# A change to a kernel

A Trainium2 kernel in raw Bass. Each change is traced through the code before it is run; then its result is given, and at the end why.

## The inputs

The reference program's inputs, by name, type and shape:

~~~text
x: float32 [8, 256, 512]
ctx_2048: float32 [8, 256, 512]
mask_BxSx4224_bf0: bool [8, 256, 1056]
mask_1xSxS2_ff0: float32 [1, 256, 256]
L0_xattn_wq: float32 [512, 512]
L0_xattn_wk: float32 [512, 512]
L0_xattn_wv: float32 [512, 512]
L0_xattn_wo: float32 [512, 512]
L0_ffn_gate_w: float32 [2048, 512]
L0_ffn_gate_b: float32 [2048]
L0_ffn_val_w: float32 [2048, 512]
L0_ffn_val_b: float32 [2048]
L0_ffn_out_w: float32 [512, 2048]
L0_ffn_out_b: float32 [512]
L1_xattn_Wq: float32 [512, 2048]
L1_xattn_bq: float32 [2048]
L1_xattn_Wk: float32 [512, 512]
L1_xattn_bk: float32 [512]
L1_xattn_Wv: float32 [512, 512]
L1_xattn_bv: float32 [512]
L1_xattn_Wo: float32 [2048, 512]
L1_xattn_qn_w: float32 [128]
L1_xattn_kn_w: float32 [128]
L1_ffn_router_w: float32 [8, 512]
L1_ffn_gate_w: float32 [8, 512, 352]
L1_ffn_up_w: float32 [8, 512, 352]
L1_ffn_down_w: float32 [8, 352, 512]
L1_ffn_s_gate_w: float32 [512, 704]
L1_ffn_s_gate_b: float32 [704]
L1_ffn_s_up_w: float32 [512, 704]
L1_ffn_s_up_b: float32 [704]
L1_ffn_s_down_w: float32 [704, 512]
L1_ffn_s_down_b: float32 [512]
~~~

## The kernel

This version passes the check below. Parts that the changes do not touch are left out, as marked.

~~~python
import math
from contextlib import ExitStack
import concourse.bass as bass
from concourse import mybir
ALU = mybir.AluOpType
ACT = mybir.ActivationFunctionType
AX = mybir.AxisListType
F32 = mybir.dt.float32
F32R = mybir.dt.float32r
BF16 = mybir.dt.bfloat16
U32 = mybir.dt.uint32
P = 128
# ... lines 13 to 22 left out
class Phase(ExitStack):
# ... lines 24 to 26 left out
    def semaphore(self, name):
# ... lines 28 to 32 left out
    def start(self):
        engines = (self.nc.gpsimd, self.nc.vector, self.nc.scalar, self.nc.tensor, self.nc.sync)
        for n, s in enumerate(self.semaphores if self.first else ()):
# ... lines 36 to 79 left out
class First:
    def __init__(self, wq, K, V, xT, mask, bq, bqg, ahead):
        self.wq, self.K, self.V, self.xT, self.mask, self.bq, self.bqg = wq, K, V, xT, mask, bq, bqg
# ... lines 83 to 118 left out
def attention0(nc, banks, X, eps, ident, ones, low, mid, high, keep, kv, x_dram, ctx_dram, ctxT_dram, w_dram, B, S, ahead,
               wk1_dram, wv1_dram, f_dram, gb_dram):
    T = B * S // P
    QT = S // P
# ... lines 123 to 129 left out
    with Phase(nc) as ctx:
        def sem(name):
            return ctx.semaphore("a0_" + name)
# ... lines 133 to 140 left out
        probs = [r.take(f"a0_probs{j}", [P, 2 * S]) for j, r in enumerate((mid, high))]
# ... lines 142 to 146 left out
        sb = lambda name, shape: high.take("a0_" + name, shape)
# ... lines 148 to 260 left out
        def _(act):
# ... lines 262 to 294 left out
            def turn(i, more):
# ... lines 296 to 302 left out
                for t in range(QT):
                    act.wait_ge(s_nmax, i * QT + t + 1)
                    act.activation(probs[t][:], bank[t][:], ACT.Exp, bias=nmax[:, t:t + 1],
# ... lines 306 to 456 left out
        def _(pe):
# ... lines 458 to 484 left out
            def turn(i, more):
# ... lines 486 to 520 left out
                else:
                    pe.wait_ge(s_asum, 1)
                    pe.matmul(tot[:, 0:N], ones[:], keep.asums[:], start=True, stop=True).then_inc(s_tot, 1)
# ... lines 524 to 540 left out
def keys_values_ternary(nc, banks, X, eps, ident, ahead, keep, kv, prep, stored, W, rstd, f_dram, bias_dram, ctxT_dram, bk_dram,
                        bv_dram, qn_dram, kn_dram, k_dram, v_dram, B, S, G):
    T = B * S // P
    QT = S // P
# ... lines 545 to 551 left out
    with Phase(nc) as ctx:
        def sem(name):
            return ctx.semaphore("kv_" + name)
        mem = Region(nc, keep.base)
        kst, vst = mem.take("kv_kst", [P, 2, G, S]), mem.take("kv_vst", [P, 2, QT, D])
        kf = [mem.take(f"kv_kf{j}", [P, G, HD]) for j in range(2)]
        ksq = [mem.take(f"kv_ksq{j}", [P, G, HD]) for j in range(2)]
# ... lines 559 to 566 left out
        sb = lambda name, shape: mem.take("kv_" + name, shape)
        bv = sb("bv", [P, D])
        qn, kn, wn, eps_rms = (sb(n, [P, 1]) for n in ("qn", "kn", "wn", "eps_rms"))
        ksum, krms, rk = (sb(n, [P, T, G]) for n in ("ksum", "krms", "rk"))
# ... lines 571 to 574 left out
        s_const, s_small, s_wn = sem("constants"), sem("small_loaded"), sem("norm_weight")
# ... lines 576 to 622 left out
        def _(pool):
# ... lines 624 to 633 left out
            pool.memset(eps_rms[:], RMS_EPS).then_inc(s_const, 1)
# ... lines 635 to 645 left out
        def _(act):
# ... lines 647 to 653 left out
            def squares(t):
                act.wait_ge(s_kf, t + 1)
                after(act, s_kt, max(t - 1, 0))
                act.activation(ksq[t % 2][:], kf[t % 2][:], ACT.Square).then_inc(s_ksq, 1)
            def root(t):
                act.wait_ge(s_ksum, t + 1)
                act.activation(krms[:, t, :], ksum[:, t, :], ACT.Sqrt, bias=eps_rms[:], scale=1.0 / HD).then_inc(s_krms, 1)
            def keys_out(t):
# ... lines 662 to 665 left out
                act.activation(kst[:, b % 2, :, t % QT * P:(t % QT + 1) * P],
                               ktb[t % 2][:].rearrange("p (g s) -> p g s", g=G), ACT.Copy, scale=wn[:]).then_inc(s_kev, 1)
            def scaled(n):
                act.wait_ge(s_ring[n % RING], n // RING * 16 + 16)
                w = n // NCH
                act.activation(ring[n % RING][:], ring[n % RING][:], ACT.Identity, bias=magic[:],
                               scale=rgamma[:, w:w + 1]).then_inc(s_sc, 1)
            def round_x(t):
                act.wait_ge(s_sx, 1)
                act.activation(prep.xn[:, t, :], prep.xn[:, t, :], ACT.Identity, bias=magic[:],
                               scale=prep.sx[:, t:t + 1]).then_inc(s_xr, 1)
            context_hi(READY)
            act.wait_ge(s_const, 1)
            for t in range(T):
# ... lines 680 to 684 left out
                if t == 0:
                    act.wait_ge(s_mv, QT)
                    act.activation(std[:], mv[:, :, 1], ACT.Sqrt, bias=eps[:]).then_inc(s_std, 1)
# ... lines 688 to 698 left out
        def _(dve):
# ... lines 700 to 706 left out
            def normed(t):
# ... lines 708 to 710 left out
                dve.tensor_tensor(ksq[t % 2][:], kf[t % 2][:], rk[:, t, :].unsqueeze(2).broadcast_to([P, G, HD]),
# ... lines 712 to 725 left out
            def last_statistics():
                for t in range(T - QT, T):
                    dve.bn_stats(stats[:, t - T + QT, :], X[:, t, :]).then_inc(s_stats, 1)
                for j, t in enumerate(range(T - QT, T)):
# ... lines 730 to 788 left out
        @block.tensor
        def _(pe):
            def keys(t):
                after(pe, s_clo, t + 1 - READY)
                after(pe, s_kf, max(t - 1, 0))
                for k in range(KD):
                    last = matmul3(pe, kb[t % 2][:], part(cT[t % 3], slice(None), k), part(wk, slice(None), k), k == 0,
                                   k == KD - 1)
                last.then_inc(s_k, 1)
            def transposed(t):
                pe.wait_ge(s_kn, t + 1)
                after(pe, s_kev, max(t - 1, 0))
                for g in range(G):
                    last = pe.transpose(ktb[t % 2][:, g * P:(g + 1) * P], ksq[t % 2][:, g, :], ident[:])
                last.then_inc(s_kt, 1)
            def values(t):
                after(pe, s_vf, max(t - 1, 0))
                for k in range(KD):
                    last = matmul3(pe, vb[t % 2][:], part(cT[t % 3], slice(None), k), part(wv, slice(None), k), k == 0,
                                   k == KD - 1)
                last.then_inc(s_v, 1)
            for t in range(T - 1):
                keys(t)
                if t >= 2:
                    transposed(t - 2)
                if t < T - 2:
                    values(t)
            keys(T - 1)
            transposed(T - 3)
            values(T - 2)
            values(T - 1)
            transposed(T - 2)
            transposed(T - 1)
def ffn0_attention1(nc, banks, X, eps, ident, ones, limit, W, keep, prep, stored, rstd, x1T_dram, ahead, first, wq1,
                    wq_dram, wo_dram, mask_dram, bq_dram, k_dram, v_dram, last, last_drams, B, S, G):
    T = B * S // P
    H = W[0].shape[2]
    NH = H // 512
    KH = H // P
    GT = 4
    GROUPS = [(t, t + GT) for t in range(0, T, GT)]
    READY = 2
    XS = 2 * GT
    HALF = H // 2
    NR = 6
    QT = S // P
    NB = 2
    C = NB * S
    NC = B // NB
    HG = 4
    CT = C // P
    U = NC * HG
    HD = P
    RMS_EPS = 1e-6
    wg, wv, fwo = W
    group = lambda t: next(g for g, (a, b) in enumerate(GROUPS) if a <= t < b)
    with Phase(nc) as ctx:
        def sem(name):
            return ctx.semaphore("f0_" + name)
        def sema(name):
            return ctx.semaphore("a1_" + name)
        mem, over = Region(nc, prep.end), Region(nc, keep.area)
        bv, xn, xq, bo, rT = prep.bv, prep.xn, prep.xq, prep.bo, prep.rT
        ax, qx, sx, sg, sv, rg, r6, rrest = (prep.ax, prep.qx, prep.sx, prep.sg, prep.sv, prep.rg, prep.r6, prep.rrest)
        gamma, gb6, mv, identb, magic = keep.gamma, keep.gb6, keep.mv, keep.identb, keep.magic
        h = [mem.take(f"f0_h{j}", [P, H]) for j in range(2)]
        hqT = [mem.take(f"f0_hqT{j}", [P, KH, P], BF16) for j in range(2)]
        x1T = [mem.pair(f"f0_x1T{j}", [P, KD, P]) for j in range(2)]
        x1n = [mem.take(f"f0_x1n{j}", [P, D]) for j in range(2)]
        hq = mem.take("f0_hq", [P, H], BF16)
        sc = [over.take(f"a1_scores{j}", [P, CT, S]) for j in range(2)]
        q = [over.pair(f"a1_q{j}", [P, C]) for j in range(2)]
        sq = [over.take(f"a1_sq{j}", [P, C]) for j in range(2)]
        K = [first.K, over.pair("a1_K", [P, C])]
        V = [first.V, over.pair("a1_V", [P, CT, HD])]
        over = Region(nc, prep.end)
        oT = over.pair("a1_oT", [P, HG, C])
        pT = [over.pair(f"a1_pT{b}", [P, QT, S]) for b in range(NB)]
        wo = over.pair("a1_wo", [P, HG, D])
        assert over.offset == mem.offset
# ... lines 869 to 875 stand in the diff
        sb = lambda name, shape, dt=F32: mem.take("f0_" + name, shape, dt)
        gs = [sb(f"gs{j}", [P, 512]) for j in range(2)]
        xqT = [sb(f"xqT{j}", [P, KD, P], BF16) for j in range(3)]
        vv = [sb(f"vv{j}", [P, 512]) for j in range(2)]
        ahalf = sb("ahalf", [P, T, 2])
        ah, qh, sh, so = (sb(n, [P, T]) for n in ("ah", "qh", "sh", "so"))
        mhalf = sb("mhalf", [P, 1])
        stats1, mv1 = sb("stats1", [P, T, 6]), sb("mv1", [P, T, 2])
        ve1, rstd1, nmr1 = (sb(n, [P, T]) for n in ("ve1", "rstd1", "nmr1"))
        assert mem.offset <= limit
        wq = [first.wq, wq1]
        wraw, xT, mask, bq = ahead.raw, first.xT, first.mask, first.bq
        gb, vb, x1b, fob, xb = banks[0:2], banks[2:4], banks[5], banks[6], banks[7][:].bitcast(BF16)
        qb, scb, ptb, ob, ssb = banks[0:2], banks[2:4], banks[4:6], banks[6], banks[7]
        s_id = sem("constants")
        s_xn, s_ax, s_qx, s_sx, s_sg, s_rg, s_rp = (sem(n) for n in (
            "xn", "absmax_x", "step_x", "scale_x", "product_scales", "gate_rscale", "gate_rscale_parts"))
        s_xr, s_xq, s_xT, s_rT, s_xTc, s_bo = (sem(n) for n in (
            "x_rounded", "xq", "xqT_product", "rT_product", "xqT_copied", "out_bias_added"))
        s_g, s_gs, s_v, s_vv, s_h = (sem(n) for n in ("gate", "silu", "val", "val_biased", "h"))
        s_half, s_ah, s_qh, s_sh, s_so, s_hr, s_hq = (sem(n) for n in (
            "absmax_half", "absmax_h", "step_h", "scale_h", "out_scale", "h_rounded", "hq"))
        s_st1, s_mv1, s_ve1, s_rstd1, s_nmr1, s_x1n, s_x1T, s_x1hi, s_x1lo = (sem(n) for n in (
            "next_stats", "next_mean_var", "next_var_eps", "next_rstd", "next_shift", "next_xn", "next_xT", "next_xT_hi",
            "next_xT_lo"))
        s_x1st = [sem(f"next_xT{j}_stored") for j in range(2)]
        s_raw, s_fhi, s_flo = sem("next_loaded"), sem("next_w_hi"), sem("next_w_lo")
        s_chunk = [sem(f"next_chunk{c}_loaded") for c in range(2)]
        s_hT, s_fout, s_fadded = sem("hqT_transposed"), sem("out"), sem("added")
        s_const, s_bqg = sema("constants"), sema("group_bias")
        s_wload = ctx.queue_semaphore("a1_w_loaded")
        s_wqhi, s_wqlo, s_wohi, s_wolo = sema("wq_hi"), sema("wq_lo"), sema("wo_hi"), sema("wo_lo")
        s_kraw, s_vraw = (ctx.queue_semaphore(f"a1_{n}_loaded") for n in "KV")
# ... lines 909 to 915 stand in the diff
        s_lstats, s_lmv, s_lve, s_lhalf = sema("last_stats"), sema("last_mean_var"), sema("last_var_eps"), sema("halves")
        ctx.start()
        block = ctx.enter_context(nc.Block())
        @block.sync
        def _(sp):
            def chunk(c):
                for n, x in enumerate((xT[c].hi, xT[c].lo)):
                    sp.dma_start(f32(x[:]), x1T_dram[n][:, :, c * C:(c + 1) * C]).then_inc(s_chunk[c], 16)
            def hidden_transposed(t):
                sp.wait_ge(s_hq, t + 1)
                if t >= 2:
                    sp.wait_ge(s_fout, t - 1)
                sp.dma_start_transpose(hqT[t % 2][:], hq[:]).then_inc(s_hT, 16)
            def next_stored(t):
                cols = slice(t * P, (t + 1) * P)
                sp.wait_ge(s_x1lo, t + 1)
                sp.dma_start(x1T_dram[0][:, :, cols], f32(x1T[t % 2].hi[:])).then_inc(s_x1st[t % 2], 16)
                sp.dma_start(x1T_dram[1][:, :, cols], f32(x1T[t % 2].lo[:])).then_inc(s_x1st[t % 2], 16)
            def keys_values(n):
                g, c = n // NC, n % NC
                if n > 1:
                    sp.wait_ge(s_klo, n - 1)
                sp.dma_start(first.Kraw.rearrange("p (a n) -> p a n", a=1),
                             k_dram[:, g:g + 1, c * C:(c + 1) * C]).then_inc(s_kraw, 16)
                if n > 1:
                    sp.wait_ge(s_vlo, n - 1)
                sp.dma_start(first.Vraw, v_dram[:, c * CT:(c + 1) * CT, g * HD:(g + 1) * HD]).then_inc(s_vraw, 16)
            sp.dma_start(ahead.raw[:], wq_dram[:, :, 0:D]).then_inc(s_raw, 16)
            sp.dma_start(first.mask[:], mask_dram).then_inc(s_raw, 16)
            sp.dma_start(first.bq[:], bq_dram).then_inc(s_raw, 16)
            for s in stored:
                sp.wait_ge(s, B // 2 * 32)
            sp.dma_start(first.Kraw.rearrange("p (a n) -> p a n", a=1), k_dram[:, 0:1, 0:C]).then_inc(s_raw, 16)
            sp.dma_start(first.Vraw, v_dram[:, 0:C // P, 0:P]).then_inc(s_raw, 16)
            for t in range(T):
                if t == T - 1:
                    sp.wait_ge(s_v, T * NH)
                    for j in range(2):
                        sp.wait_ge(s_x1st[j], CT // 2 * 32)
                    chunk(0)
                hidden_transposed(t)
                if t >= 4:
                    next_stored(t - 4)
            for j in range(2):
                sp.wait_ge(s_x1st[j], CT * 32)
            chunk(1)
            sp.wait_ge(s_flo, len(first.splits))
            keys_values(1)
            for t in range(T - 4, T):
                next_stored(t)
            for j in range(2):
                sp.wait_ge(s_x1st[j], T // 2 * 32)
            gw, uw, rw_dram, sdb_dram, gb_dram, ub_dram = last_drams
            sp.dma_start(last.rw[:], rw_dram).then_inc(last.small_loaded, 16)
            sp.dma_start(last.sdb[:], sdb_dram.partition_broadcast(P)).then_inc(last.small_loaded, 16)
            sp.dma_start(last.gbias[:], gb_dram).then_inc(last.small_loaded, 16)
            sp.dma_start(last.ubias[:], ub_dram).then_inc(last.small_loaded, 16)
            sp.dma_start(last.g[:], gw).then_inc(last.weights_loaded, 16)
            sp.dma_start(last.u[:], uw).then_inc(last.weights_loaded, 16)
            for n in range(G * NC):
                if n and n + 1 < G * NC:
                    keys_values(n + 1)
                if n + 2 < G * NC:
                    c = (n + 2) % NC
                    sp.wait_ge(fq.mm, (n + 1) * HG)
                    for m, x in enumerate((xT[n % 2].hi, xT[n % 2].lo)):
                        sp.dma_start(f32(x[:]), x1T_dram[m][:, :, c * C:(c + 1) * C]).then_inc(s_xc[n % 2], 16)
        @block.gpsimd
        def _(pool):
            pool.memset(mhalf[:], -0.5).then_inc(s_id, 1)
            pool.wait_ge(s_id, 1)
            def next_rstd(t):
                c = slice(t, t + 1)
                pool.wait_ge(s_mv1, t + 1)
# ... lines 990 to 995 stand in the diff
            def wq_lo(g):
                pool.wait_ge(s_wqhi, g)
                pool.tensor_tensor(wq[g % 2].lo[:], wraw[:], f32(wq[g % 2].hi[:]), ALU.subtract).then_inc(s_wqlo, 1)
                pool.wait_ge(s_wqlo, g)
                pool.dma_start(wraw[:], wo_dram[:, g * HG:(g + 1) * HG, :]).then_inc(s_wload, 16)
            def wo_lo(g):
                pool.wait_ge(s_wohi, g + 1)
                pool.tensor_tensor(wo.lo[:], wraw[:], f32(wo.hi[:]), ALU.subtract).then_inc(s_wolo, 1)
                if g + 1 < G:
                    pool.wait_ge(s_wolo, g + 1)
                    pool.dma_start(wraw[:], wq_dram[:, :, (g + 1) * HG * HD:(g + 2) * HG * HD]).then_inc(s_wload, 16)
            def keys_lo(n):
                pool.wait_ge(s_khi, n)
                pool.tensor_tensor(K[n % 2].lo[:], first.Kraw, f32(K[n % 2].hi[:]), ALU.subtract).then_inc(s_klo, 1)
            def values_lo(n):
# ... lines 1011 to 1018 stand in the diff
                    u = n * NH + j
                    pool.wait_ge(s_vv, u + 1)
                    pool.wait_ge(s_gs, u + 1)
                    if n >= 2:
                        pool.wait_ge(s_hq, n - 1)
                    pool.tensor_tensor(h[n % 2][:, j * 512:(j + 1) * 512], vv[u % 2][:], gs[u % 2][:],
                                       ALU.mult).then_inc(s_h, 1)
                after(pool, s_xn, n + 1 - GT)
                pool.tensor_tensor(X[:, n, :], X[:, n, :], bo[:], ALU.add).then_inc(s_bo, 1)
                if n >= 3:
                    next_rstd(n - 3)
                if n == 1:
                    for k, (pair, raw) in enumerate(first.splits):
                        pool.wait_ge(s_fhi, k + 1)
                        pool.tensor_tensor(pair.lo[:], raw, f32(pair.hi[:]), ALU.subtract).then_inc(s_flo, 1)
            pool.wait_ge(s_flo, len(first.splits))
# ... lines 1035 to 1044 stand in the diff
                    wo_lo(g)
                if i == U // 2 and g + 1 < G:
                    wq_lo(g + 1)
                if n + 1 < G * NC:
                    if i % HG == 0:
                        keys_lo(n + 1)
                    if i % HG == 1:
                        values_lo(n + 1)
            pool.wait_ge(s_lve, 1)
            pool.tensor_tensor(last.rstd[:, 0:T - CT], last.ve[:, 0:T - CT], last.mhalf[:, 0:T - CT], ALU.pow)
        @block.scalar
        def _(act):
            def round_x(t):
                after(act, s_sx, group(t))
                row = xn[:, t % XS, :]
                act.activation(row, row, ACT.Identity, bias=magic[:], scale=sx[:, t:t + 1]).then_inc(s_xr, 1)
            def xT_copy(t):
                if t >= 3:
                    act.wait_ge(s_v, (t - 2) * NH)
                act.wait_ge(s_rT, t + 1)
                act.activation(rT[t % 3][0:NR, :], xb[0:NR, D:D + P], ACT.Copy)
                act.activation(xqT[t % 3][:], xb[:, 0:D].rearrange("p (k s) -> p k s", k=KD), ACT.Copy).then_inc(s_xTc, 1)
            def silu(t, j):
                u = t * NH + j
                act.wait_ge(s_g, u + 1)
                after(act, s_h, max(u - 1, 0))
                act.activation(gs[u % 2][:], gb[u % 2][:], ACT.Silu, scale=sg[:, t:t + 1]).then_inc(s_gs, 1)
            def round_h(t):
                act.wait_ge(s_sh, t + 1)
                act.activation(h[t % 2][:], h[t % 2][:], ACT.Identity, bias=magic[:], scale=sh[:, t:t + 1]).then_inc(s_hr, 1)
            def next_norm(t):
                act.wait_ge(s_nmr1, t + 1)
                after(act, s_x1T, max(t - 1, 0))
                act.activation(x1n[t % 2][:], X[:, t, :], ACT.Identity, bias=nmr1[:, t:t + 1],
                               scale=rstd1[:, t:t + 1]).then_inc(s_x1n, 1)
            def next_hi(t):
                act.wait_ge(s_x1T, t + 1)
                after(act, s_x1st[t % 2], t // 2 * 32)
                act.activation(x1T[t % 2].hi[:], x1b[:].rearrange("p (k s) -> p k s", k=KD), ACT.Copy).then_inc(s_x1hi, 1)
            def wq_hi(g):
                act.wait_ge(s_wload, g * 32)
                after(act, fq.mm, (g - 1) * U)
                after(act, fq.lo, (g - 1) * U)
                act.activation(wq[g % 2].hi[:], wraw[:], ACT.Copy).then_inc(s_wqhi, 1)
                act.activation(bqg[g % 2][:], bq[:, g * HG:(g + 1) * HG], ACT.Copy).then_inc(s_bqg, 1)
            def wo_hi(g):
                act.wait_ge(s_wload, g * 32 + 16)
                for s in s_x1st if g == 0 else ():
                    act.wait_ge(s, T // 2 * 32)
                after(act, s_out, g * NC * CT)
                act.activation(wo.hi[:], wraw[:], ACT.Copy).then_inc(s_wohi, 1)
            def keys_hi(n):
                act.wait_ge(s_kraw, n * 16)
                after(act, s_sc, (n - 1) * HG)
                act.activation(K[n % 2].hi[:], first.Kraw, ACT.Copy).then_inc(s_khi, 1)
            def values_hi(n):
                act.wait_ge(s_vraw, n * 16)
                after(act, fo.mm, (n - 1) * HG)
                act.activation(V[n % 2].hi[:], first.Vraw, ACT.Copy).then_inc(s_vhi, 1)
            def queries(u, g, i, begin=False):
                act.wait_ge(fq.mm, u + 1)
                if not begin:
                    act.wait_ge(s_ssq, u - 1)
# ... lines 1108 to 1114 stand in the diff
                    act.wait_ge(s_nmax, u * NB + t // QT + 1)
                    row = sc[i % 2][:, t, :]
                    act.activation(row, row, ACT.Exp, bias=nmax[:, i % 2, t:t + 1],
                                   accum_out=den[:, i % 2, t:t + 1]).then_inc(s_exp, 1)
            def transposed(u):
                for b in range(NB):
                    act.wait_ge(ft.mm, u * NB + b + 1)
                    act.activation(pT[b].hi[:], ptb[b][:].rearrange("p (k s) -> p k s", k=QT), ACT.Copy).then_inc(ft.hi, 1)
            def output(u, n, i):
                act.wait_ge(fo.mm, u + 1)
                if i % HG == 0:
                    after(act, s_out, n * CT)
                act.activation(oT.hi[:, i % HG, :], ob[:], ACT.Copy).then_inc(fo.hi, 1)
            xT_copy(0)
            xT_copy(1)
            for n in range(T):
                silu(n, 0)
                if n >= 1:
                    round_h(n - 1)
                silu(n, 1)
                if n >= 5:
                    next_hi(n - 5)
                if n + 2 < T:
                    round_x(n + 2)
                silu(n, 2)
                silu(n, 3)
                if n >= 4:
                    next_norm(n - 4)
                if n + 2 < T:
                    xT_copy(n + 2)
                if n == 1:
                    act.wait_ge(s_raw, 80)
                    for pair, raw in first.splits:
                        act.activation(pair.hi[:], raw, ACT.Copy).then_inc(s_fhi, 1)
                    act.activation(first.bqg[:], first.bq[:, 0:first.bqg.shape[1]], ACT.Copy)
            round_h(T - 1)
            next_hi(T - 5)
            next_norm(T - 4)
            queries(0, 0, 0, True)
            next_hi(T - 4)
            next_norm(T - 3)
            queries(1, 0, 1, True)
            next_hi(T - 3)
            exp(0, 0)
            next_norm(T - 2)
            queries(2, 0, 2)
            next_hi(T - 2)
            next_norm(T - 1)
            next_hi(T - 1)
            for u in range(G * U):
                g, i, n = u // U, u % U, u // HG
                transposed(u)
                if u + 1 < G * U:
                    exp(u + 1, i + 1)
                if u + 3 < G * U:
                    queries(u + 3, (u + 3) // U, i + 3)
                if i == 0:
                    wo_hi(g)
                if i == U // 2 and g + 1 < G:
                    wq_hi(g + 1)
                if n + 1 < G * NC:
                    if i % HG == 0:
                        keys_hi(n + 1)
                    if i % HG == 1:
                        values_hi(n + 1)
                output(u, n, i)
        @block.vector
        def _(dve):
            def norm(t):
                dve.tensor_scalar(xn[:, t % XS, :], X[:, t, :], mv[:, t, 0:1], rstd[:, t:t + 1], ALU.subtract,
                                  ALU.mult).then_inc(s_xn, 1)
            def largest(g):
                a, b = GROUPS[g]
                dve.wait_ge(s_xn, b - GT)
                dve.tensor_reduce(ax[:, a:b], xn[:, a % XS:a % XS + b - a, :], AX.X, ALU.max,
                                  apply_absolute_value=True).then_inc(s_ax, 1)
            def scales(g):
                c = slice(*GROUPS[g])
                n = c.stop - c.start
                dve.wait_ge(s_ax, g)
# ... lines 1195 to 1257 left out
            def queries(u, i):
                dve.wait_ge(fq.hi, u + 1)
                dve.scalar_tensor_tensor(q[i % 2].lo[:], qb[i % 2][:], bqg[u // U % 2][:, i % HG:i % HG + 1],
                                         f32(q[i % 2].hi[:]), ALU.add, ALU.subtract).then_inc(fq.lo, 1)
            def square_sums(u, i):
                dve.wait_ge(s_ssq, u + 1)
                dve.tensor_scalar(ssq[:, i % HG, :], ssb[:, 0:CT], HD * RMS_EPS, None, ALU.add).then_inc(s_ssqc, 1)
            def scores(u, i):
                dve.wait_ge(s_rq, u + 1)
                dve.wait_ge(s_sc, u + 1)
                for b in range(NB):
# ... lines 1269 to 1273 left out
            def maxima(u, i):
                for b in range(NB):
# ... lines 1276 to 1285 left out
            def transposed(u):
                for b in range(NB):
                    dve.wait_ge(ft.hi, u * NB + b + 1)
# ... lines 1289 to 1360 left out
            square_sums(1, 1)
            next_lo(T - 2)
            next_shift(T - 1)
            scores(1, 1)
            maxima(1, 1)
            next_lo(T - 1)
            normalise(0, 0)
            for u in range(G * U):
                i, n = u % U, u // HG
                if u + 2 < G * U:
                    square_sums(u + 2, i + 2)
                transposed(u)
                if u + 1 < G * U:
                    normalise(u + 1, i + 1)
                if u + 2 < G * U:
                    scores(u + 2, i + 2)
                if u + 3 < G * U:
                    queries(u + 3, i + 3)
                if u + 2 < G * U:
                    maxima(u + 2, i + 2)
                if n > (G - 1) * NC:
                    statistics(n - 1, (n % NC - 1) * CT + i % HG)
                    if u == G * U - 1:
                        dve.wait_ge(s_lmv, T - CT)
                        dve.tensor_scalar(last.ve[:, 0:T - CT], last.mv[:, 0:T - CT, 1], LN_EPS, None, ALU.add).then_inc(s_lve, 1)
                output(u, i)
                if i % HG == HG - 1:
                    add(n, n % NC)
        @block.tensor
        def _(pe):
            def x_transposed(t):
                after(pe, s_xq, t + 1 - READY)
                after(pe, s_xTc, t)
                for c in range(KD):
                    last = pe.transpose(xb[:, c * P:(c + 1) * P], xq[t % 2][:, c * P:(c + 1) * P], identb[:])
                last.then_inc(s_xT, 1)
                after(pe, s_rp, group(t) * 5)
                pe.transpose(xb[0:NR, D:D + P], r6[:, t, :], identb[:]).then_inc(s_rT, 1)
            def next_xT(t):
                pe.wait_ge(s_x1n, t + 1)
                after(pe, s_x1lo, t)
                for k in range(KD):
                    last = pe.transpose(x1b[:, k * P:(k + 1) * P], x1n[t % 2][:, k * P:(k + 1) * P], ident[:])
                last.then_inc(s_x1T, 1)
            def up(t, quarters):
                pe.wait_ge(s_xTc, t + 1)
                for j in quarters:
                    u = t * NH + j
                    cols = slice(j * 512, (j + 1) * 512)
                    after(pe, s_gs, max(u - 1, 0))
                    pe.matmul(gb[u % 2][:], rT[t % 3][:], gb6[:, cols], start=True, stop=False)
                    for c in range(KD):
                        last = pe.matmul(gb[u % 2][:], xqT[t % 3][:, c, :], wg[:, c, cols], start=False, stop=c == KD - 1)
                    last.then_inc(s_g, 1)
                    after(pe, s_vv, max(u - 1, 0))
                    for c in range(KD):
                        last = pe.matmul(vb[u % 2][:], xqT[t % 3][:, c, :], wv[:, c, cols], start=c == 0, stop=c == KD - 1)
                    last.then_inc(s_v, 1)
            def down(t):
                pe.wait_ge(s_hT, t * 16 + 16)
                after(pe, s_fadded, t)
                for c in range(KH):
                    last = pe.matmul(fob[:], hqT[t % 2][:, c, :], fwo[:, c, :], start=c == 0, stop=c == KH - 1)
                last.then_inc(s_fout, 1)
            def queries(u, begin=False):
                g, n, i, h = u // U, u // HG, u % U, u % HG
                if g and i == 0:
                    pe.wait_ge(s_wqlo, g)
                if begin:
                    pe.wait_ge(s_gs, T * NH - 1 + u)
                    pe.wait_ge(s_chunk[0], 32)
                    pe.wait_ge(s_flo, len(first.splits))
                else:
                    pe.wait_ge(fq.lo, u - 1)
                if n == 1 and h == 0:
                    pe.wait_ge(s_chunk[1], 32)
                if n >= 2 and h == 0:
                    pe.wait_ge(s_xc[n % 2], n // 2 * 32)
                for k in range(KD):
                    last = matmul3(pe, qb[i % 2][:], part(wq[g % 2], slice(None), k, slice(h * HD, (h + 1) * HD)),
# ... lines 1441 to 1453 stand in the diff
                c = n % NC
                pe.wait_ge(fq.lo, u + 1)
                if u == 0:
                    pe.wait_ge(s_vv, T * NH)
                after(pe, s_masked, u * CT)
                if n and i % HG == 0:
                    pe.wait_ge(s_klo, n)
                for b in range(NB):
                    for t in range(QT):
                        r = b * QT + t
                        last = matmul3(pe, scb[b][:, t * S:(t + 1) * S],
                                       part(q[i % 2], slice(None), slice(r * P, (r + 1) * P)),
                                       part(K[c % 2], slice(None), slice(b * S, (b + 1) * S)), True, True)
                last.then_inc(s_sc, 1)
            def transposed(u, n, i):
                if u == 0:
                    pe.wait_ge(s_x1lo, T)
                if i % HG == 0:
                    after(pe, s_added, n * CT)
                for b in range(NB):
                    for t in range(QT):
                        r = b * QT + t
                        pe.wait_ge(s_p, u * CT + r + 1)
                        for k in range(QT):
                            last = pe.transpose(ptb[b][:, k * S + t * P:k * S + (t + 1) * P],
                                                sc[i % 2][:, r, k * P:(k + 1) * P], ident[:])
                    last.then_inc(ft.mm, 1)
            def output(u):
                i, n = u % U, u // HG
                v = V[n % 2]
                if n and i % HG == 0:
                    pe.wait_ge(s_vlo, n)
                if u == 0:
                    pe.wait_ge(s_fadded, T)
                after(pe, fo.lo, u)
                for b in range(NB):
                    pe.wait_ge(ft.lo, u * NB + b + 1)
                    for k in range(QT):
                        last = matmul3(pe, ob[:, b * S:(b + 1) * S], part(v, slice(None), b * QT + k),
                                       part(pT[b], slice(None), k), k == 0, k == QT - 1)
                last.then_inc(fo.mm, 1)
            def project(u, n):
                pe.wait_ge(fo.lo, u)
                for t0 in range(0, CT, 2):
                    for heads in (range(HG - 1), range(HG - 1, HG)):
                        for t in (t0, t0 + 1):
                            if t0:
                                pe.wait_ge(s_added, n * CT + t - 1)
                            pe.wait_ge(fo.lo, u + (1 if HG - 1 in heads else 0))
                            for k in heads:
                                last = matmul3(pe, ptb[t % 2][:], part(oT, slice(None), k, slice(t * P, (t + 1) * P)),
                                               part(wo, slice(None), k), k == 0, k == HG - 1)
                            if HG - 1 in heads:
                                last.then_inc(s_out, 1)
            x_transposed(0)
            x_transposed(1)
            for n in range(T):
                up(n, range(1))
                if n >= 5:
                    next_xT(n - 5)
                up(n, range(1, NH))
                if n >= 2:
                    down(n - 2)
                if n + 2 < T:
                    x_transposed(n + 2)
            next_xT(T - 5)
            down(T - 2)
            queries(0, True)
            next_xT(T - 4)
            queries(1, True)
            down(T - 1)
            square_sums(0, 0)
            next_xT(T - 3)
            scores(0)
            queries(2)
            square_sums(1, 1)
            next_xT(T - 2)
            scores(1)
            next_xT(T - 1)
            for u in range(G * U):
                g, i, n = u // U, u % U, u // HG
                if i % HG == 0 and u + 2 < G * U:
                    square_sums(u + 2, i + 2)
                transposed(u, n, i)
                if i % HG and u + 2 < G * U:
                    square_sums(u + 2, i + 2)
                if u + 3 < G * U:
                    queries(u + 3)
                if u + 2 < G * U:
# ... lines 1543 to 1551 left out
def feed_forward1(nc, banks, X, ident, ones, area, limit, last, weight, slot, group_expert, token, gw_dram, uw_dram, dw_dram, xn_dram,
                  xn_rows, xT_dram, y_dram, y_rows, out_dram, T, E, I, ND, NS):
    TOP = 2
    C = 512
    NC = T * P // C
    CT = C // P
# ... lines 1558 to 1568 left out
    tiles = [(q, column(g) + b) for q, (g, size) in enumerate(order) for b in range(size)]
    NT = len(tiles)
    begin = [next(n for n, (p, _) in enumerate(tiles) if p == q) for q in range(NG)] + [NT]
# ... lines 1572 to 1580 left out
    with Phase(nc) as ctx:
        def sem(name):
            return ctx.semaphore("r_" + name)
# ... lines 1584 to 1618 left out
        sb = lambda name, shape, dt=F32: mem.take("r_" + name, shape, dt)
        rw, sdb, gbias, ubias, stats, mv, rstd = last.rw, last.sdb, last.gbias, last.ubias, last.stats, last.mv, last.rstd
        rw2 = sb("rw2", [P, KD, 2 * E], F32R)
        fold = sb("fold", [2 * E, E])
# ... lines 1623 to 1628 left out
        before = sb("before", [P, P])
        cnt, scan0, scan1, base = (sb(n, [P, T, E]) for n in ("cnt", "scan0", "scan1", "base"))
        totals, earlier = sb("totals", [P, T, E]), sb("earlier", [P, T, E])
# ... lines 1632 to 1652 left out
        s_const, s_rw, s_d0 = sem("constants"), sem("router_weight_lo"), sem("first_down_loaded")
# ... lines 1654 to 1662 left out
        s_lg, s_lgc, s_fold = sem("logit_rows"), sem("logit_rows_copied"), sem("fold")
# ... lines 1664 to 1684 left out
        def _(sp):
# ... lines 1686 to 1717 left out
            def chunk_load(c):
                for n, x in enumerate((xc[2 + c % 2].hi, xc[2 + c % 2].lo)):
                    sp.dma_start(f32(x[:]).rearrange("p k s -> p (k s)"), xT_dram[n][:, c, :]).then_inc(s_xc[c % 2], 16)
            down(0, slice(E, E + 1))
            for t in range(T):
                sp.wait_ge(s_xn, t + 1)
                sp.dma_start(xn_rows[:, t, :], xn[t % CT][:]).then_inc(s_xst[t % CT], 16)
                if t % CT == CT - 1:
                    c = t // CT
                    sp.wait_ge(tr.lo, t + 1)
                    for n, x in enumerate((xc[c].hi, xc[c].lo)):
# ... lines 1729 to 1760 left out
        def _(pool):
# ... lines 1762 to 1772 left out
            pool.iota(row_ids[:], pattern=[[1, P]], base=0, channel_multiplier=0,
                      allow_small_or_imprecise_dtypes=True).then_inc(s_const, 1)
            pool.iota(own_row[:], pattern=[[1, 1]], base=0, channel_multiplier=1,
                      allow_small_or_imprecise_dtypes=True).then_inc(s_const, 1)
            pool.affine_select(out=before[:], in_=ones[:], compare_op=ALU.is_gt, fill=0.0, base=0,
                               pattern=[[1, P]], channel_multiplier=-1).then_inc(s_const, 1)
            pool.tensor_tensor(fold[:], ident[0:2 * E, 0:E], ident[0:2 * E, E:2 * E], ALU.add).then_inc(s_fold, 1)
# ... lines 1780 to 1814 left out
        def _(act):
# ... lines 1816 to 1848 left out
            def shared_silu(v):
# ... lines 1850 to 1853 left out
                act.activation(sg[q][r, :], gb[q][r, :], ACT.Silu, bias=gbias[r, v // SV, m:m + 1]).then_inc(s_sg, 1)
# ... lines 1855 to 1925 left out
        def _(dve):
# ... lines 1927 to 2019 left out
            def counts():
# ... lines 2021 to 2023 left out
                dve.wait_ge(s_const, 3)
# ... lines 2025 to 2232 left out
        def _(pe):
# ... lines 2234 to 2247 left out
            def logit(c):
                pe.wait_ge(s_lgc, c + 1)
                after(pe, s_logc, c)
                for t in range(CT):
                    last = pe.matmul(yb[1][:, t * E:(t + 1) * E], lg[c % 2][:, t * P:(t + 1) * P], fold[:], start=True,
# ... lines 2253 to 2337 left out
            pe.wait_ge(s_fold, 1)
# ... lines 2339 to 2361 left out
            for b, w in enumerate((before, ones)):
# ... lines 2363 to 2390 left out
def program(nc, a, out, stop=4):
    B, S, _ = a["x"].shape
    T = B * S // P
    with ExitStack() as ctx:
# ... lines 2395 to 2398 left out
        ones = ctx.enter_context(nc.sbuf_tensor("ones", [P, P], F32))
        banks = [ctx.enter_context(nc.psum_tensor(f"bank{j}", [P, 512], F32)) for j in range(8)]
        s_const = ctx.enter_context(nc.semaphore("constants"))
        s_out = ctx.enter_context(nc.semaphore("stored"))
        with nc.Block() as block:
            @block.gpsimd
            def _(pool):
                pool.memset(eps[:], LN_EPS).then_inc(s_const, 1)
                pool.memset(ident[:], 0.0).then_inc(s_const, 1)
                pool.memset(ones[:], 1.0).then_inc(s_const, 1)
                pool.wait_ge(s_const, 2)
                pool.affine_select(out=ident[:], in_=ident[:], compare_op=ALU.not_equal, fill=1.0, base=0,
                                   pattern=[[-1, P]], channel_multiplier=1).then_inc(s_const, 1)
        tok = lambda ap: ap.rearrange("b s d -> (b s) d").rearrange("(t p) d -> p t d", p=P)
        ktile = lambda ap: ap.rearrange("(k p) n -> p k n", p=P)
        G, HG, C = 4, 4, 512
        k_dram = nc.dram_tensor("K", (P, G, B * S), F32, kind="Internal").ap()
        v_dram = nc.dram_tensor("V", (P, T, D), F32, kind="Internal").ap()
        x1T_dram = [nc.dram_tensor(f"x1T_{n}", (P, KD, B * S), F32, kind="Internal").ap() for n in ("hi", "lo")]
        E, I = a["rwT"].shape[1], a["egw"].shape[2]
        top = nc.sbuf_usable_end // 64 * 64 - LAST
        last = Last(Region(nc, top), outer.queue_semaphore, T, E, I)
        with Phase(nc) as cx:
# ... lines 2422 to 2439 left out
            first = First(Pair(cx, nc, "a1_wq0", [P, KD, HG * P]), Pair(cx, nc, "a1_K0", [P, C]),
                          Pair(cx, nc, "a1_V0", [P, C // P, P]), xT, sb("a1_mask", [P, S // P, S]), sb("a1_bq", [P, G * HG]),
# ... lines 2442 to 2447 left out
            attention0(nc, banks, X, eps, ident, ones, at_slab, keep.base, keep.high, keep, kv, tok(a["x"]), tok(a["ctx"]),
                       ktile(a["ctxT"]), [ktile(a[n]) for n in ("wqT", "wkT", "wvT", "woT")], B, S, ahead, ktile(a["Wk"]),
                       ktile(a["Wv"]), weights, a["gb"])
            keys_values_ternary(nc, banks, X, eps, ident, ahead, keep, kv, prep, stored, W, rstd, weights,
                                [a[n] for n in ("gb", "vb", "ob")], ktile(a["ctxT"]), a["bk"], a["bv"], a["qn"], a["kn"], k_dram,
                                v_dram, B, S, G)
            ffn0_attention1(nc, banks, X, eps, ident, ones, nc.sbuf_usable_end, W, keep, prep, stored, rstd, x1T_dram, ahead,
                            first, wq1, ktile(a["Wq"]), ktile(a["Wo"]), a["mask"].rearrange("(t p) s -> p t s", p=P), a["bqT"],
                            k_dram, v_dram, last, (ktile(a["egw"][E]), ktile(a["euw"][E]), ktile(a["rwT"]), a["sdb"], a["egb"],
                                                   a["eub"]), B, S, G)
        if stop >= 4:
# ... lines 2459 to 2466 left out
            with ExitStack() as cx:
# ... lines 2468 to 2472 left out
                feed_forward1(nc, banks, X, ident, ones, area, top, last, weight, slot, group_expert, token, a["egw"], a["euw"],
# ... lines 2474 to 2480 left out
def _layout(inputs):
# ... lines 2482 to 2484 left out
    E, _, I = g("L1_ffn_gate_w").shape
# ... lines 2486 to 2488 left out
    def bias(n):
# ... lines 2490 to 2492 left out
    return {
# ... lines 2494 to 2498 left out
        "egb": bias("gate"), "eub": bias("up"),
# ... lines 2500 to 2521 left out
~~~

## The check

Each version is built for the chip and then run in the instruction-level simulator with its race detector on. The run must end, and the outputs must be finite and agree with the reference within bounds. A version can fail by a data race, a semaphore race, a deadlock, NaN or inf, wrong values, a read of memory that it has not written, or a refusal by the build. The simulator fills memory that was never written with NaN and refuses most reads of bytes that still belong to an earlier tile. The race detector takes semaphore waits and drains, with what follows from them, as order. Queue order serves between TensorE's matmuls and transposes, except in the row-tile case below; on another engine it does not order a compute instruction's write after an earlier compute instruction's read, whatever the distance. It also counts as data races, when nothing orders them, two engines on one PSUM bank and 32-partition quadrant, reads included; two matmuls from different row tiles of one tiling mode into one bank and quadrant; and two Pool instructions in which different Q7 cores both read or both write the same 16 partitions, the cores being counted from each operand's start partition. A wait on an engine's compute instruction covers its earlier compute instructions. Most reads of SBUF or PSUM bytes last written under another tensor's name are refused, padding included.

## Change 1, to the kernel above

~~~diff
--- before.py
+++ after.py
@@ -869,7 +869,7 @@
         sb = lambda name, shape, dt=F32: mem.take("a1_" + name, shape, dt)
         bqg = [first.bqg, sb("bqg", [P, HG])]
         ssq = sb("ssq", [P, HG, CT])
-        qhalf = sb("qhalf", [P, CT])
+        qhalf, batch = sb("qhalf", [P, CT]), sb("batch", [P, NB])
         rq = sb("rq", [P, HG, CT])
         nmax, den, rden = (sb(n, [P, 2, CT]) for n in ("nmax", "den", "rden"))
         assert mem.offset <= last.limit
@@ -909,7 +909,7 @@
         s_khi, s_klo, s_vhi, s_vlo = (sema(n) for n in ("k_hi", "k_lo", "v_hi", "v_lo"))
         s_xc = [ctx.queue_semaphore(f"a1_x{j}_loaded") for j in range(2)]
         fq, ft, fo = (Flow(ctx, nc, "a1_" + n) for n in ("q", "pT", "oT"))
-        s_sq, s_ssq, s_ssqc, s_rq = sema("q_squared"), sema("q_sum"), sema("q_sum_copied"), sema("q_rstd")
+        s_sq, s_fold, s_ssq, s_ssqc, s_rq = sema("q_squared"), sema("q_squares_folded"), sema("q_sum"), sema("q_sum_copied"), sema("q_rstd")
         s_sc, s_masked, s_nmax, s_exp, s_rden, s_p = (sema(n) for n in (
             "scores", "masked", "nmax", "exp", "rden", "probs"))
         s_out, s_added = sema("out"), sema("added")
@@ -990,6 +990,9 @@
                 pool.tensor_tensor(ve1[:, c], mv1[:, t, 1:2], eps[:], ALU.add).then_inc(s_ve1, 1)
                 pool.wait_ge(s_ve1, t + 1)
                 pool.tensor_tensor(rstd1[:, c], ve1[:, c], mhalf[:], ALU.pow).then_inc(s_rstd1, 1)
+            def fold(u, i):
+                pool.wait_ge(s_sq, u * 4 + 4)
+                pool.tensor_tensor(sq[i % 2][:, 0:S], sq[i % 2][:, 0:S], sq[i % 2][:, S:2 * S], ALU.add).then_inc(s_fold, 1)
             def rstd(u, h):
                 pool.wait_ge(s_ssqc, u + 1)
                 pool.tensor_tensor(rq[:, h % HG, :], ssq[:, h % HG, :], qhalf[:], ALU.pow).then_inc(s_rq, 1)
@@ -1011,8 +1014,13 @@
                 pool.wait_ge(s_vhi, n)
                 pool.tensor_tensor(V[n % 2].lo[:], first.Vraw, f32(V[n % 2].hi[:]), ALU.subtract).then_inc(s_vlo, 1)
             pool.memset(qhalf[:], -0.5).then_inc(s_const, 1)
+            pool.memset(batch[:], 0.0).then_inc(s_const, 1)
+            pool.wait_ge(s_const, 2)
+            for b in range(NB):
+                lanes = slice(b * P // 2, (b + 1) * P // 2)
+                pool.tensor_copy(batch[lanes, b:b + 1], ones[lanes, 0:1]).then_inc(s_const, 1)
+                pool.wait_ge(s_const, b + 3)
             pool.memset(last.mhalf[:], -0.5).then_inc(s_lhalf, 1)
-            pool.wait_ge(s_const, 1)
             pool.wait_ge(s_lhalf, 1)
             for n in range(T):
                 for j in range(NH):
@@ -1035,10 +1043,15 @@
             pool.dma_start(wraw[:], wo_dram[:, 0:HG, :]).then_inc(s_wload, 16)
             for t in range(T - 3, T):
                 next_rstd(t)
+            fold(0, 0)
+            fold(1, 1)
             rstd(0, 0)
+            fold(2, 2)
             rstd(1, 1)
             for u in range(G * U):
                 g, i, n = u // U, u % U, u // HG
+                if u + 3 < G * U:
+                    fold(u + 3, i + 3)
                 if u + 2 < G * U:
                     rstd(u + 2, i + 2)
                 if i == 0:
@@ -1108,7 +1121,10 @@
                 if g:
                     act.wait_ge(s_bqg, g)
                 b = bqg[g % 2][:, i % HG:i % HG + 1]
-                act.activation(sq[i % 2][:], qb[i % 2][:], ACT.Square, bias=b).then_inc(s_sq, 1)
+                for n, lanes in enumerate((slice(0, P // 2), slice(P // 2, P))):
+                    for m, to in enumerate((slice(0, P // 2), slice(P // 2, P))):
+                        act.activation(sq[i % 2][to, (n ^ m) * S:((n ^ m) + 1) * S], qb[i % 2][lanes, m * S:(m + 1) * S],
+                                       ACT.Square, bias=bqg[g % 2][lanes, i % HG:i % HG + 1]).then_inc(s_sq, 1)
                 act.activation(q[i % 2].hi[:], qb[i % 2][:], ACT.Identity, bias=b).then_inc(fq.hi, 1)
             def exp(u, i):
                 for t in range(CT):
@@ -1441,13 +1457,12 @@
                                    part(xT[n % 2], slice(None), k), k == 0, k == KD - 1)
                 last.then_inc(fq.mm, 1)
             def square_sums(u, i):
-                pe.wait_ge(s_sq, u + 1)
+                pe.wait_ge(s_fold, u + 1)
                 if u == 0:
                     pe.wait_ge(s_xTc, T)
                 after(pe, s_ssqc, u)
-                for t in range(CT):
-                    last = pe.matmul(ssb[:, t:t + 1], sq[i % 2][:, t * P:(t + 1) * P], ones[:, 0:1], start=True,
-                                     stop=True)
+                for t in range(QT):
+                    last = pe.matmul(ssb[:, t:t + QT + 1:QT], sq[i % 2][:, t * P:(t + 1) * P], batch[:], start=True, stop=True)
                 last.then_inc(s_ssq, 1)
             def scores(u):
                 i, n = u % U, u // HG
~~~

### Trace

1. Hunks in order.
   - Allocation: `batch` [P, NB] is taken in `mem` after `qhalf`, so later `a1_` and `f0_` tiles move up slightly.
   - Semaphores: one new name, `s_fold`.
   - Pool helper `fold(u, i)`: waits `s_sq` at `u * 4 + 4`, adds the halves of `sq[i % 2]` in place, increments `s_fold`.
   - Pool setup: memset of `batch`, two 64-partition copies from `ones`, and waits on `s_const` at 2, 3 and 4 in place of 1.
   - Pool main order: `fold(0)`, `fold(1)`, `rstd(0)`, `fold(2)`, `rstd(1)`; then `fold(u + 3)` before `rstd(u + 2)`.
   - ACT `queries`: one Square becomes four half-partition Squares, each incrementing `s_sq`.
   - PE `square_sums`: waits `s_fold`; two N=2 matmuls with a stepped output into `ssb` (bank 7).

2. Shapes. `q` tiles are [P, C] and `qb[i % 2]` is a [P, 512] bank read whole, so C = 512. With NB = 2, S = 256, QT = 2 and CT = 4. Waits such as `CT * 32` for `chunk(1)`, against a final `T // 2 * 32`, need at least two chunks, so NC >= 2 and U = 4 * NC >= 8.

3. Do the four Squares cover `sq` correctly? (n, m) runs:
   - (0,0): lanes 0-63, columns 0-255, to partitions 0-63, columns 0-255.
   - (0,1): lanes 0-63, columns 256-511, to partitions 64-127, columns 256-511.
   - (1,0): lanes 64-127, columns 0-255, to partitions 0-63, columns 256-511.
   - (1,1): lanes 64-127, columns 256-511, to partitions 64-127, columns 0-255.

   All four quarters are written once and are disjoint. The lower half holds batch 0, the upper half batch 1. The bias slice uses the input's lanes, so each query channel meets its own bias. No byte of `sq` is left under another name.

4. Are these operands legal? Input and output each start at partition 0 or 64 and cover 64 partitions; the Trainium skill gives each operand its own start address and one channel count. The input is fp32 PSUM, the output fp32 SBUF, the bias a [64, 1] SBUF scalar. The name `n` in the loop replaces no value that `queries` uses afterwards, and `b` remains for `q.hi`. Closed.

5. `fold` adds columns 256-511 onto 0-255. Partition p < 64 gets the squares of channels p and p+64 for batch 0; partition p >= 64 gets both channels for batch 1. `batch` is 1 in column 0 on 0-63 and in column 1 on 64-127. The matmul with `sq[:, t*P:(t+1)*P]` thus gives [128, 2], one full channel sum per batch. The output slice is 0:3:2 = {0, 2} for t = 0 and 1:4:2 = {1, 3} for t = 1. `scores` numbers rows `r = b * QT + t`, so columns 0..3 are right and `ssb[:, 0:CT]` is full. Both operands are fp32, with N equal on rhs and output.

6. Does the second `start=True` damage the first result? It clears bits over the bank, not data, as the Trainium skill's PSUM page states, and neither matmul accumulates. Columns 0 and 2 keep their values.

7. Setup of `batch`. `qhalf` memset gives 1, `batch` memset 2, then `wait_ge(s_const, 2)`. The copy for b = 0 makes 3 and is waited; b = 1 makes 4 and is waited. Do different Q7 cores meet? The copy at 64-127 counts cores 0-3 on partitions that the memset gave to cores 4-7. The wait at 2 separates them, and the wait at 4 separates that copy from the next memset. The reads of `ones[lanes, 0:1]` are separated the same way, and `ones` was written whole under its own name in the first block. All increments come from one engine. PE reads `batch` only after `s_fold`, which a Pool instruction raises after the wait at 4. Closed.

8. Orders on `sq`. The fold waits all four increments: u = 0 waits 4, u = 1 waits 8, u = 5 waits 24. PE waits `s_fold >= u + 1`. The next writer of that slot, ACT `queries(u)`, has `act.wait_ge(s_ssq, u - 1)`, which is the completion of `square_sums(u - 2)`, itself behind `fold(u - 2)`. So the overwrite is behind the Pool accesses and the PE read. The in-place fold writes exactly the range that it reads as in0; in1 is disjoint. Its operands start at partition 0, so cores match.

9. Orders on `qb`. PE refills a bank after `fq.lo` of u - 2; DVE's lo waits `fq.hi`, incremented by the ACT instruction after the four Squares, and such a wait covers earlier ACT instructions. ACT and DVE stay apart on the bank. Closed.

10. Does the Pool prologue cycle? `rstd(0)` now stands behind `fold(1)`, so behind ACT `queries(1)`, which follows `next_norm(T - 3)`. Could DVE place `next_shift(T - 3)` after `scores(0)`, in the lines left out? PE runs `next_xT(T - 3)`, which waits `s_x1n` from that `next_norm`, before `scores(0)`; DVE `scores(0)` waits `s_sc`. So the shift already precedes it. `fold(0)` needs only `queries(0)`.

11. `rstd(1)` stands behind `fold(2)`, so behind ACT `exp(0, 0)`, `next_norm(T - 2)` and `queries(2)`. These need maxima(0), `next_shift(T - 2)`, `s_ssq` 1 and PE `queries(2)`. The printed DVE tail has `next_shift(T-1)`, `scores(1, 1)`, `maxima(1, 1)`, `normalise(0, 0)`, so maxima(0) lies earlier. `s_ssq` 1 needs only `fold(0)`. PE `queries(2)` comes after `scores(0)` and before `square_sums(1)`. No cycle.

12. Middle trip u = 4. Pool `fold(7)` waits ACT `queries(7)`. ACT first does `transposed(4)` and `exp(5)`. The maxima of 5 ran in DVE's trip 3 and needed `rstd(5)`, from Pool's trip 3. `queries(7)` waits `s_ssq` 6, i.e. `square_sums(5)` in PE's trip 3, fed by `fold(5)` in Pool's trip 2. PE `queries(7)` waits `fq.lo` 6, from DVE's trip 2, and is printed ahead of the `u + 2` block that follows. PE `transposed(4)` needs normalise(4) of DVE trip 3 and `s_added`, from the end of that trip. None needs `rstd(6)`, which stands behind this fold. `wo_hi`, `keys_hi` and `values_hi` are behind `queries(u + 3)` on ACT, matching the Pool order.

13. Group edge: with U = 8, `fold(8)` at i = 5 needs PE `queries(8)`, which waits `s_wqlo` 1. Pool issued `wq_lo(1)` at i = 4, one trip earlier. For larger U the margin grows. The chunk loads wait `fq.mm` and earlier `s_klo`/`s_vlo`, raised trips before. Last trip: the guard ends folds at u = G*U - 4, giving G*U in all, as many as `square_sums` uses.

14. Space: `batch` holds 8 bytes per partition. The padding and the slack under `last.limit` are in lines left out, and the total cannot be formed. One semaphore is added; the count cannot be formed either.

15. Forecast: no fault shows. The riskiest access is the in-place fold on `sq`, closed by `act.wait_ge(s_ssq, u - 1)` and `pe.wait_ge(s_fold, u + 1)`; the riskiest order is `fold(u + 3)` ahead of `rstd(u + 2)`, closed by step 12. The residue is the unseen space slack. A pass is expected.

Verdict before the run: it passes the check (chance of passing: 82 in 100).

### Result

The version passed the check. It also gave the right result on a Trainium2 chip.

## Why change 1 passed

A near version failed with a data race:

~~~text
RaceCondition: Serialization hazard (Pool instruction with Q7 core 0 writing SBUF partitions 64-79 then Pool instruction with Q7 core 4 writing SBUF partitions 64-79): the earlier instruction is Pool instruction #86 and engine Pool is only synchronized with Pool instructions through #84 when the current instruction issues; two Q7 cores both reading, or both writing, the same 16 SBUF partitions at the same time can corrupt data and hang the Pool engine (seen on trn2 hardware). Make the Pool engine wait for the earlier instruction's completion before it issues the current one.
Earlier instruction:
[cut]
~~~

From that version to this one:

~~~diff
--- before.py
+++ after.py
@@ -1020,6 +1020,6 @@
                 lanes = slice(b * P // 2, (b + 1) * P // 2)
                 pool.tensor_copy(batch[lanes, b:b + 1], ones[lanes, 0:1]).then_inc(s_const, 1)
+                pool.wait_ge(s_const, b + 3)
             pool.memset(last.mhalf[:], -0.5).then_inc(s_lhalf, 1)
-            pool.wait_ge(s_const, 4)
             pool.wait_ge(s_lhalf, 1)
             for n in range(T):
~~~

The easiest place to break was the Pool setup of `batch`. `pool.tensor_copy(batch[lanes, b:b + 1], ones[lanes, 0:1])` for b = 1 starts at partition 64. Cores are counted from that start, so core 0 writes 64-79. The memsets of `batch` and `last.mhalf` start at partition 0, so core 4 writes those partitions. `pool.wait_ge(s_const, 2)` separates the first memset from the copy. The last in-loop `pool.wait_ge(s_const, b + 3)`, value 4, separates the copy from `pool.memset(last.mhalf[:], -0.5)`.

The near version drops the in-loop wait and places `pool.wait_ge(s_const, 4)` after that memset. Its message has core 0, then core 4, writing 64-79, with Pool synchronized only through #84. Likely #84 is the `batch` memset, #86 the b = 1 copy, and the later instruction the `last.mhalf` memset. The different destinations do not help.

The message states the deciding rule: two cores writing the same 16 partitions need a completion wait between their instructions. The Trainium skill supports it: consecutive Pool instructions are no barrier between Q7 cores.

The arithmetic also holds: four disjoint Squares, one fold, then two stepped matmuls give columns {0, 2} and {1, 3}.

The trace in hindsight. The forecast was right. Step 7 decided it: "the wait at 4 separates that copy from the next memset" is exactly the order that the near version lacks.

Two statements are false. Step 10, "`fold(0)` needs only `queries(0)`": on Pool it also stands behind `next_rstd` for T - 3 to T - 1, whose waits on `s_mv1` reach T. Step 11, "`s_ssq` 1 needs only `fold(0)`": `square_sums(0, 0)` also waits `s_xTc` at T and stands behind `down(T - 1)` on PE.

Steps 10 and 11 rest partly on DVE order in lines left out, and step 14 leaves the space and semaphore totals open. The pass settles these doubts for the build and the simulated run.

To carry over. When a Pool operand starts at partition 64 beside full-partition Pool instructions, count the Q7 cores from each operand's start and check for a completion wait before and after it, even where the neighbour writes another tile.
